# The order in which the attention phase visits the sixteen query row blocks of each of its two groups

A Trainium2 kernel in raw Bass, reviewed for correctness before it was run.

## The reference

~~~python
import numpy as np
import jax
import jax.numpy as jnp
def _softmax(x, axis=-1):
    return jax.nn.softmax(x, axis=axis)
def _gelu(x):
    return jax.nn.gelu(x, approximate=True)
def _silu(x):
    return jax.nn.silu(x)
def _sigmoid(x):
    return jax.nn.sigmoid(x)
def _layernorm(x, axis=-1, eps=1e-05):
    m = jnp.mean(x, axis=axis, keepdims=True)
    v = jnp.var(x, axis=axis, keepdims=True)
    return (x - m) / jnp.sqrt(v + eps)
def _scatter_add(tgt, idx, src, axis=0):
    return tgt.at[idx].add(src)
def _segment_sum(src, seg, n):
    return jax.ops.segment_sum(src, seg, n)
kernel_name = 'mk_macaron_d1_jaxref_r4_947a31'
def setup_inputs(seed: int=0):
    np.random.seed(seed)
    _w = jnp.asarray
    def _L0_attn_setup():
        import jax, jax.numpy as jnp
        import numpy as np
        H = 32
        HKV = 8
        D = 1024
        HD = D // H
        S = 256
        MASK_OUT = 0.9
        MIN_REMAIN = 128
        THETA = 10000.0
        def rope_tables(seq_len, hd):
            inv_freq = 1.0 / THETA ** (jnp.arange(0, hd, 2, dtype=jnp.float32) / hd)
            t = jnp.arange(seq_len, dtype=jnp.float32)
            freqs = jnp.outer(t, inv_freq)
            emb = jnp.concatenate([freqs, freqs], axis=-1)
            return (jnp.cos(emb), jnp.sin(emb))
        def rotate_half(x):
            x1, x2 = jnp.split(x, 2, axis=-1)
            return jnp.concatenate([-x2, x1], axis=-1)
        def apply_rope(x, cos, sin):
            return x * cos + rotate_half(x) * sin
        key = jax.random.key(seed)
        k0, k1, k2, k3, k4 = jax.random.split(key, 5)
        hidden_states = jax.random.normal(k0, (1, S, D), jnp.float32)
        Wq = jax.random.normal(k1, (D, D), jnp.float32) * 0.02
        Wk = jax.random.normal(k2, (HKV * HD, D), jnp.float32) * 0.02
        Wv = jax.random.normal(k3, (HKV * HD, D), jnp.float32) * 0.02
        Wo = jax.random.normal(k4, (D, D), jnp.float32) * 0.02
        return {'hidden_states': hidden_states, 'Wq': Wq, 'Wk': Wk, 'Wv': Wv, 'Wo': Wo}
    _L0_attn_in = _L0_attn_setup()
    def _L0_ffn_setup():
        import jax, jax.numpy as jnp
        import numpy as np
        K_TOP = 8
        key = jax.random.key(seed)
        k1, k2, k3 = jax.random.split(key, 3)
        B, S, H, E = (4, 1024, 1024, 64)
        hidden_states = jax.random.normal(k1, (B, S, H), dtype=jnp.float32)
        router_weight = jax.random.normal(k2, (E, H), dtype=jnp.float32)
        router_bias = jnp.zeros((E,), dtype=jnp.float32)
        expert_bias = jax.random.normal(k3, (E, H), dtype=jnp.float32) * 0.1
        return {'hidden_states': hidden_states, 'router_weight': router_weight, 'router_bias': router_bias, 'expert_bias': expert_bias}
    _L0_ffn_in = _L0_ffn_setup()
    _d = {'L0_attn_hidden_states': _L0_attn_in['hidden_states'], 'L0_attn_Wq': _L0_attn_in['Wq'], 'L0_attn_Wk': _L0_attn_in['Wk'], 'L0_attn_Wv': _L0_attn_in['Wv'], 'L0_attn_Wo': _L0_attn_in['Wo'], 'L0_ffn_router_weight': _L0_ffn_in['router_weight'], 'L0_ffn_router_bias': _L0_ffn_in['router_bias'], 'L0_ffn_expert_bias': _L0_ffn_in['expert_bias']}
    _x0 = _d['L0_attn_hidden_states']
    _d['L0_attn_hidden_states'] = jax.random.normal(jax.random.fold_in(jax.random.key(seed), 1), (1, 2048, 1024), dtype=_x0.dtype)
    del _x0
    return _d
def reference(L0_attn_hidden_states, L0_attn_Wq, L0_attn_Wk, L0_attn_Wv, L0_attn_Wo, L0_ffn_router_weight, L0_ffn_router_bias, L0_ffn_expert_bias):
    def _L0_attn_ref(hidden_states, Wq, Wk, Wv, Wo):
        import jax, jax.numpy as jnp
        import numpy as np
        H = 32
        HKV = 8
        D = 1024
        HD = D // H
        S = 256
        MASK_OUT = 0.9
        MIN_REMAIN = 128
        THETA = 10000.0
        def rope_tables(seq_len, hd):
            inv_freq = 1.0 / THETA ** (jnp.arange(0, hd, 2, dtype=jnp.float32) / hd)
            t = jnp.arange(seq_len, dtype=jnp.float32)
            freqs = jnp.outer(t, inv_freq)
            emb = jnp.concatenate([freqs, freqs], axis=-1)
            return (jnp.cos(emb), jnp.sin(emb))
        def rotate_half(x):
            x1, x2 = jnp.split(x, 2, axis=-1)
            return jnp.concatenate([-x2, x1], axis=-1)
        def apply_rope(x, cos, sin):
            return x * cos + rotate_half(x) * sin
        B, Sq, Dm = hidden_states.shape
        dtype = hidden_states.dtype
        neg = jnp.finfo(dtype).min
        q = (hidden_states @ Wq.T).reshape(B, Sq, H, HD).transpose(0, 2, 1, 3)
        k = (hidden_states @ Wk.T).reshape(B, Sq, HKV, HD).transpose(0, 2, 1, 3)
        v = (hidden_states @ Wv.T).reshape(B, Sq, HKV, HD).transpose(0, 2, 1, 3)
        rep = H // HKV
        k = jnp.repeat(k, rep, axis=1)
        v = jnp.repeat(v, rep, axis=1)
        cos, sin = rope_tables(Sq, HD)
        qr = apply_rope(q, cos, sin)
        kr = apply_rope(k, cos, sin)
        draft = jnp.einsum('bhqd,bhkd->bhqk', qr, kr)
        qi = jnp.arange(Sq)
        ki = jnp.arange(Sq)
        causal_future = qi[:, None] < ki[None, :]
        draft = draft + jnp.where(causal_future, neg, jnp.asarray(0.0, dtype))
        num_remain = max(min(Sq, MIN_REMAIN), Sq - int(Sq * MASK_OUT))
        _, draft_indices = jax.lax.top_k(draft, num_remain)
        mask = jnp.full((B, H, Sq, Sq), neg, dtype)
        b_idx = jnp.arange(B)[:, None, None, None]
        h_idx = jnp.arange(H)[None, :, None, None]
        s_idx = jnp.arange(Sq)[None, None, :, None]
        mask = mask.at[b_idx, h_idx, s_idx, draft_indices].set(0.0)
        mask = jnp.where(causal_future[None, None, :, :], neg, mask)
        scores = jnp.einsum('bhqd,bhkd->bhqk', qr, kr) / np.sqrt(HD).astype(np.float32) + mask
        attn = jax.nn.softmax(scores, axis=-1)
        out = jnp.einsum('bhqk,bhkd->bhqd', attn, v)
        out = out.transpose(0, 2, 1, 3).reshape(B, Sq, Dm)
        return out @ Wo.T
    def _L0_ffn_ref(hidden_states, router_weight, router_bias, expert_bias):
        import jax, jax.numpy as jnp
        import numpy as np
        K_TOP = 8
        B, S, H = hidden_states.shape
        E = router_weight.shape[0]
        T = B * S
        flat = hidden_states.reshape(T, H)
        logits = jnp.einsum('th,eh->te', flat, router_weight) + router_bias
        scores = jax.nn.softmax(logits, axis=-1)
        topk_w, topk_idx = jax.lax.top_k(scores, K_TOP)
        w_sum = topk_w.sum(axis=-1, keepdims=True)
        w_dense = jnp.zeros((T, E), dtype=scores.dtype).at[jnp.arange(T)[:, None], topk_idx].add(topk_w)
        bias_mix = jnp.einsum('te,eh->th', w_dense, expert_bias)
        out = flat * w_sum + bias_mix
        return out.reshape(B, S, H)
    x = L0_attn_hidden_states
    x = x + 0.5 * _L0_ffn_ref(_layernorm(x, axis=-1), L0_ffn_router_weight, L0_ffn_router_bias, L0_ffn_expert_bias)
    x = x + _L0_attn_ref(_layernorm(x, axis=-1), L0_attn_Wq, L0_attn_Wk, L0_attn_Wv, L0_attn_Wo)
    x = x + 0.5 * _L0_ffn_ref(_layernorm(x, axis=-1), L0_ffn_router_weight, L0_ffn_router_bias, L0_ffn_expert_bias)
    return x
_drawn_inputs = setup_inputs
def setup_inputs(seed=0):
    import zlib
    import numpy as np
    out = dict(_drawn_inputs(seed))
    spreads = {'L0_ffn_router_bias': (0.0, 0.8)}
    factors = {'L0_attn_Wq': 2.863, 'L0_attn_Wk': 2.668}
    for name, (base, spread) in spreads.items():
        noise = np.random.default_rng([zlib.crc32(name.encode()), seed]).standard_normal(out[name].shape)
        drawn = base * np.exp(spread * noise) if base else spread * noise
        out[name] = jnp.asarray(drawn.astype(out[name].dtype))
    for name, factor in factors.items():
        out[name] = (out[name] * factor).astype(out[name].dtype)
    return out
~~~

## The kernel before

This version passed the check below.

Parts that the change does not touch are left out, as marked.

~~~python
from contextlib import ExitStack
import math
import numpy as np
import concourse.bass as bass
from concourse import mybir
ALU = mybir.AluOpType
ACT = mybir.ActivationFunctionType
AX = mybir.AxisListType
F32 = mybir.dt.float32
BF16 = mybir.dt.bfloat16
I32 = mybir.dt.int32
P = 128
S, D = 2048, 1024
H, HKV, HD = 32, 8, 32
REP = H // HKV
E, TOP = 64, 8
KEEP = max(min(S, 128), S - int(S * 0.9))
THETA = 10000.0
EPS = 1e-5
SCALE = float(np.float32(1.0) / np.sqrt(np.float32(HD)))
TILES = S // P
DC = D // P
QK = (H + HKV) * HD
QKC = QK // P
QKV = QK + HKV * HD
PARTS = 3
VW = HD + 1
BANK = 512
MASKED = -2.0 ** 124
OPEN = -2.0 ** 123
WINDOW = 7
(TAB_Z, TAB_SLOPE, TAB_K, TAB_COUNT, TAB_OPEN, TAB_INVN, TABS) = range(7)
ORDER = list(range(1, TILES, 2)) + list(range(TILES - 2, -1, -2))
U = 2
# ... lines 35 to 40 left out
def shape_constants():
# ... lines 42 to 62 left out
    steps = np.tile(np.concatenate([np.tile(np.arange(8), REP), np.tile(np.arange(1, 9), REP)]), (P, 1)).astype(np.float32)
# ... lines 64 to 144 left out
def interleave(parts):
    parts = list(parts)
    while parts:
        parts = [p for p in parts if next(p, "end") != "end"]
# ... lines 149 to 152 left out
def semaphores(nc, ctx, names, prefix):
    return {n: ctx.enter_context(nc.semaphore(f"{prefix}_{n}")) for n in names.split()}
# ... lines 155 to 166 left out
def ffn_buffers(nc, ctx, b, phase):
    sb = lambda n, s, d=F32: ctx.enter_context(nc.sbuf_tensor(f"{phase}_{n}", s, d))
# ... lines 169 to 188 left out
FFN_SEMS = "x bn var rstd xn xT xTcopy logits negmax expd mix mixT mixTcopy mixed x1 vchain pchain out "
def phase_a(nc, b, x_dram, dram):
    with ExitStack() as ctx:
        sb = lambda n, s, d=F32: ctx.enter_context(nc.sbuf_tensor(n, s, d))
# ... lines 193 to 232 left out
        with nc.Fori(0, TILES // U) as it, ExitStack() as ctx2:
            sm = semaphores(nc, ctx2, FFN_SEMS + "tabs x1out var2 rstd2 h hT hTcopy qkv cosd sind vcopy rot qkT "
                            "qkTcopy kk mom momsum y prod sums guess high left middle low deviation momcopy", "a")
            loaded = [ctx2.enter_context(nc.semaphore(f"a_load{t}")) for t in range(U)]
# ... lines 237 to 300 left out
                        act.wait_ge(sm["hT"], t + 1)
                        act.wait_ge(sm["logits"], t + 1)
                        copy_xT(nc, t, b, 4 * t + 2, sm["hTcopy"])
                        yield
                        act.wait_ge(sm["qkv"], t + 1)
                        act.wait_ge(sm["sind"], 3 * t + 3)
                        nc.scalar.activation(b.v_all[:, it * U + t, :, 0:HD],
                                             b.psum[:, 4 * t + 2, 256:512].rearrange("p (g d) -> p g d", g=HKV),
                                             ACT.Copy).then_inc(sm["vcopy"], 1)
                        yield
                        act.wait_ge(sm["qkT"], t + 1)
                        for j, c in enumerate((0, 4, 8)):
                            w = min(4, QKC - c)
                            nc.scalar.activation(qkT[:, t, c:c + w, :].rearrange("p c n -> p (c n)"),
                                                 b.psum[:, 4 * t + j, 0:w * P], ACT.Copy).then_inc(sm["qkTcopy"], 1)
                            nc.scalar.activation(parts[:, t, 0, c:c + w, :].rearrange("p c n -> p (c n)"),
                                                 b.psum[:, 4 * t + j, 0:w * P], ACT.Copy).then_inc(sm["high"], 1)
                        yield
                        act.wait_ge(sm["left"], t + 1)
                        nc.scalar.activation(flat(parts[:, t, 1, :, :]), flat(left[:, t, :, :]), ACT.Copy)\
                            .then_inc(sm["middle"], 1)
                        yield
                    interleave(tile(t) for t in range(U))
                @block.gpsimd
                def _(pool):
                    b.plink = plink = linker(pool, sm["pchain"])
                    def tile(t):
                        rstd_pool(nc, pool, t, sm["var"], t + 1, sm["rstd"], b)
                        yield
                        pool.wait_ge(sm["xn"], t + 1)
                        rstd_pool(nc, pool, t, sm["var2"], t + 1, sm["rstd2"], b)
                        yield
                        pool.wait_ge(sm["rot"], t + 1)
                        for r in range(REP):
                            nc.gpsimd.tensor_copy(krep[:, t, :, r, :], qk[:, t, H:, :])
                        nc.gpsimd.tensor_copy(k1[:, t, :, 0:HD], qk[:, t, H:, :]).then_inc(sm["kk"], 1)
                        yield
                        pool.wait_ge(sm["deviation"], t + 1)
                        mean, sq, t0, sl = (gs[:, t, j, :] for j in range(4))
                        col = lambda c: tab[:, t, c:c + 1]
                        plink(nc.gpsimd.tensor_scalar(t0, sq, col(TAB_Z), None, ALU.mult))
                        plink(nc.gpsimd.tensor_tensor(t0, t0, mean, ALU.add))
                        plink(nc.gpsimd.tensor_scalar(t0, t0, col(TAB_OPEN), None, ALU.add))
                        plink(nc.gpsimd.tensor_scalar(sl, sq, col(TAB_SLOPE), None, ALU.mult))
                        nc.gpsimd.tensor_copy(b.t_all[:, it * U + t, :], t0)
                        nc.gpsimd.tensor_copy(b.slope_all[:, it * U + t, :], sl).then_inc(sm["guess"], 1)
                        yield
                    interleave(tile(t) for t in range(U))
                @block.vector
                def _(dve):
                    link = linker(dve, sm["vchain"])
                    def tile(t):
                        dve.wait_ge(loaded[t], 48)
                        yield from ffn_vector(nc, dve, link, t, sm, b)
                        dve.wait_ge(sm["x1"], t + 1)
                        for j in range(2):
                            last = nc.vector.bn_stats(b.stats[:, t, j * 6:j * 6 + 6],
                                                      b.x[:, t, j * BANK:(j + 1) * BANK])
                            if j:
                                link(last)
                        nc.vector.bn_aggr(b.mv[:, t, :], b.stats[:, t, :]).then_inc(sm["var2"], 1)
                        yield
                        dve.wait_ge(sm["rstd2"], t + 1)
                        dve.wait_ge(sm["xT"], t + 1)
                        nc.vector.tensor_scalar(b.xn[:, t, :], b.x[:, t, :], b.mv[:, t, 0:1], b.rstd[:, t, 0:1],
                                                ALU.subtract, ALU.mult).then_inc(sm["h"], 1)
                        yield
                        dve.wait_ge(sm["qkv"], t + 1)
                        proj = bank2(b.psum, 4 * t, QK).rearrange("p (h d) -> p h d", d=HD)
                        lo, hi = slice(0, HD // 2), slice(HD // 2, HD)
                        cos = rope[:, t:t + 1, 0:HD].broadcast_to([P, H + HKV, HD])
                        sin = rope[:, t:t + 1, HD:2 * HD]
                        nc.vector.tensor_tensor(qk[:, t, :, :], proj, cos, ALU.mult).then_inc(sm["sind"], 1)
                        nc.vector.tensor_tensor(rot[:, t, :, lo], proj[:, :, hi],
                                                sin[:, :, lo].broadcast_to([P, H + HKV, HD // 2]),
                                                ALU.mult).then_inc(sm["sind"], 1)
                        nc.vector.tensor_tensor(rot[:, t, :, hi], proj[:, :, lo],
                                                sin[:, :, hi].broadcast_to([P, H + HKV, HD // 2]),
                                                ALU.mult).then_inc(sm["sind"], 1)
                        dve.wait_ge(sm["sind"], 3 * t + 3)
                        nc.vector.tensor_tensor(qk[:, t, :, :], qk[:, t, :, :], rot[:, t, :, :],
                                                ALU.add).then_inc(sm["rot"], 1)
                        yield
                        dve.wait_ge(sm["high"], 3 * t + 3)
                        nc.vector.tensor_tensor(flat(left[:, t, :, :]), flat(qkT[:, t, :, :]),
                                                flat(parts[:, t, 0, :, :]), ALU.subtract).then_inc(sm["left"], 1)
                        yield
                        dve.wait_ge(sm["middle"], t + 1)
                        nc.vector.tensor_tensor(flat(parts[:, t, 2, :, :]), flat(left[:, t, :, :]),
                                                flat(parts[:, t, 1, :, :]), ALU.subtract).then_inc(sm["low"], 1)
                        dve.wait_ge(sm["mom"], t + 1)
                        if t:
                            dve.wait_ge(sm["momsum"], t)
                        nc.vector.tensor_tensor(moments[:, t, :, :], moments[:, 1 - t, :, :],
                                                b.psum[:, 4 * t + 3, 0:HKV * VW].rearrange("p (g d) -> p g d", g=HKV),
                                                ALU.add).then_inc(sm["momsum"], 1)
                        dve.wait_ge(sm["momsum"], t + 1)
                        nc.vector.tensor_copy(moments16[:, t, :, :], moments[:, t, :, :]).then_inc(sm["momcopy"], 1)
                        yield
                        dve.wait_ge(sm["y"], t + 1)
                        for r in range(REP):
                            y = b.psum[:, 4 * t + r, 0:HKV * VW].rearrange("p (g d) -> p g d", g=HKV)
                            copied = nc.vector.tensor_copy(sums[:, t, 1, r::REP], y[:, :, HD])
                            last = nc.vector.tensor_tensor(prod[:, t, r::REP, :], y[:, :, 0:HD], qk[:, t, r:H:REP, :],
                                                           ALU.mult)
                        copied.then_inc(sm["sums"], 1)
                        link(last)
                        link(nc.vector.tensor_reduce(sums[:, t, 0, :], prod[:, t, :, :], AX.X, ALU.add))
                        dve.wait_ge(sm["sums"], t + 1)
                        e2, s1 = sums[:, t, 0, :], sums[:, t, 1, :]
                        mean, sq, var, half = (gs[:, t, j, :] for j in range(4))
                        n = tab[:, t, TAB_INVN:TAB_INVN + 1]
                        link(nc.vector.tensor_scalar(mean, s1, n, None, ALU.mult))
                        link(nc.vector.tensor_tensor(sq, mean, mean, ALU.mult))
                        link(nc.vector.scalar_tensor_tensor(var, e2, n, sq, ALU.mult, ALU.subtract))
                        link(nc.vector.tensor_scalar(var, var, 1e-30, None, ALU.max))
                        link(nc.vector.tensor_scalar(sq.bitcast(I32), var.bitcast(I32), 0.5, float(0x1FBD0000),
                                                     ALU.mult, ALU.add))
                        for last in (False, True):
                            link(nc.vector.reciprocal(half, sq))
                            link(nc.vector.tensor_tensor(half, half, var, ALU.mult))
                            link(nc.vector.tensor_tensor(half, half, sq, ALU.add))
                            step = nc.vector.tensor_scalar(sq, half, 0.5, None, ALU.mult)
                            if last:
                                step.then_inc(sm["deviation"], 1)
                            else:
                                link(step)
                        yield
                    interleave(tile(t) for t in range(U))
            clear(nc, [*sm.values(), *loaded])
def phase_c(nc, b, dram, out):
    with ExitStack() as ctx:
        sb = lambda n, s, d=F32: ctx.enter_context(nc.sbuf_tensor(n, s, d))
        ffn_buffers(nc, ctx, b, "c")
        wo = sb("wo", [P, DC, D])
        su = semaphores(nc, ctx, "w", "sc")
        with nc.Block() as block:
            @block.sync
            def _(sp):
                sp.dma_start(wo[:, :, :], dram["wo"].rearrange("(c p) n -> p c n", p=P)).then_inc(su["w"], 16)
                load_router(sp, b, dram, su["w"])
                sp.wait_ge(su["w"], 4 * 16)
        with nc.Fori(0, TILES // U) as it, ExitStack() as ctx2:
            sm = semaphores(nc, ctx2, FFN_SEMS + "aT aTcopy proj xsum", "c")
            loaded = [ctx2.enter_context(nc.semaphore(f"c_load{t}")) for t in range(U)]
            with nc.Block() as block:
                @block.sync
                def _(sp):
                    for t in range(U):
                        rows = bass.ds((it * U + t) * P, P)
                        sp.dma_start(b.xn[:, t, :], dram["attn"][rows, :]).then_inc(loaded[t], 16)
                        sp.dma_start(b.x[:, t, :], dram["x1"][rows, :]).then_inc(loaded[t], 16)
                    for t in range(U):
                        rows = bass.ds((it * U + t) * P, P)
                        sp.wait_ge(sm["x1"], t + 1)
                        sp.dma_start(out[rows, :], b.x[:, t, :]).then_inc(sm["out"], 16)
                    sp.wait_ge(sm["out"], 16 * U)
                @block.tensor
                def _(pe):
                    def tile(t):
                        transpose8(nc, pe, t, loaded[t], 32, b, 4 * t + 2, sm["aT"])
                        yield
                        pe.wait_ge(sm["aTcopy"], 2 * t + 2)
                        for c in range(DC):
                            for j in range(2):
                                last = nc.tensor.matmul(b.psum[:, 4 * t + j, :], b.xT[:, t, c, :],
                                                        wo[:, c, j * BANK:(j + 1) * BANK],
                                                        start=(c == 0), stop=(c == DC - 1))
                        last.then_inc(sm["proj"], 1)
                        yield
                        yield from ffn_tensor(nc, pe, t, sm, b)
                    interleave(tile(t) for t in range(U))
                @block.scalar
                def _(act):
                    def tile(t):
                        act.wait_ge(sm["aT"], t + 1)
                        copy_xT(nc, t, b, 4 * t + 2, sm["aTcopy"])
                        yield
                        act.wait_ge(sm["proj"], t + 1)
                        yield from ffn_scalar(nc, act, t, sm, b)
                    interleave(tile(t) for t in range(U))
                @block.gpsimd
                def _(pool):
                    b.plink = linker(pool, sm["pchain"])
                    def tile(t):
                        rstd_pool(nc, pool, t, sm["var"], t + 1, sm["rstd"], b)
                        yield
                    interleave(tile(t) for t in range(U))
                @block.vector
                def _(dve):
                    link = linker(dve, sm["vchain"])
                    def tile(t):
                        dve.wait_ge(loaded[t], 32)
                        dve.wait_ge(sm["proj"], t + 1)
                        link(nc.vector.tensor_tensor(b.x[:, t, :], b.x[:, t, :], bank2(b.psum, 4 * t), ALU.add))
                        yield
                        yield from ffn_vector(nc, dve, link, t, sm, b)
                    interleave(tile(t) for t in range(U))
            clear(nc, [*sm.values(), *loaded])
GROUPS = 2
ORDER = list(range(TILES)) + list(range(TILES - 1, -1, -1))
GROUP = [0] * TILES + [1] * TILES
PLACES = len(ORDER)
def uses_of_slots():
    return [(p, h, c, min(2 * BANK, P * (i + 1) - 2 * BANK * c))
            for p, i in enumerate(ORDER) for h in range(REP) for c in range(-(-P * (i + 1) // (2 * BANK)))]
QUAD = 32
AMONG = 0.2
TURNED = (4, 5, 7)
LAG = 2
NEXT_SCORES = 0.8
SCALAR_STEPS = ("exp0 exp1 first0 first1 first2 first3 diff0 diff1 exp2 exp3 diff2 diff3 "
                "second0 second1 second2 second3 third0 third1 third2 third3")
COPYING = 11
ONE_BITS = 0x3F800000
Q_ROWS = ((0, 0, 1, 1), (0, 2, 1, 2))
K_ROWS = ((0, 1, 0, 1), (2, 0, 2, 1))
def phase_b(nc, b, dram):
    uses = uses_of_slots()
    evacuated = {}
    for n, (p, h, c, w) in enumerate(uses):
        evacuated[p, h] = n + 1
    chosen = [sum(i > 0 for i in ORDER[:p]) for p in range(PLACES + 1)]
    chunks = [-(-P * (i + 1) // (2 * BANK)) for i in ORDER]
    blocks_before = [sum(ORDER[q] + 1 for q in range(p)) for p in range(PLACES + 1)]
    with ExitStack() as ctx:
        sb = lambda n, s, d=F32: ctx.enter_context(nc.sbuf_tensor(n, s, d))
        q_sb = sb("q_sb", [P, 2, 2, REP, P], BF16)
        k_sb = sb("k_sb", [P, 2, TILES, P], BF16)
        v_sb = sb("v_sb", [P, TILES, GROUPS, VW])
        tg = sb("tg", [P, TILES, GROUPS * REP])
        slg = sb("slg", [P, TILES, GROUPS * REP])
        sc = sb("sc", [P, 3, REP, S])
        ex = sb("ex", [P, REP, S])
        keys = sb("keys", [P, 2, S])
        nt3 = sb("nt3", [P, 2, REP])
        junk = sb("junk", [P, 2, S], BF16)
        passed = sb("passed", [P, S], BF16)
        pT = sb("pT", [P, 4, REP * P])
        mx = sb("mx", [P, 3, 2, REP])
        nmx = sb("nmx", [P, 2, REP])
        sgn = sb("sgn", [P, 2, 3, REP])
        tt = sb("tt", [P, 2, 4, REP])
        dd = sb("dd", [P, 2, 3, REP])
        pw = sb("pw_b", [P, 8, REP])
        cnt = sb("cnt", [P, 2, REP])
        d = sb("d", [P, REP])
        js = sb("js", [P, 6, REP])
        sel = sb("sel", [P, 2, REP, 8])
        dirn = sb("dirn", [P, REP], I32)
        flip = sb("flip", [P, REP], I32)
        near = sb("near", [P, REP, 8])
        pick = sb("pick", [P, 2, REP, 8])
        dk = sb("dk", [P, 2, REP])
        gap = sb("gap", [P, 4, REP])
        bad = sb("bad", [P, QUAD])
        badT = sb("badT", [P, QUAD])
        quads = sb("quads", [P, P // QUAD])
        heads_bad = sb("heads_bad", [QUAD, QUAD])
        heads_row = sb("heads_row", [QUAD, QUAD])
        rec = sb("rec", [P, 2, REP])
        o_sb = sb("o_sb", [P, 2, REP, HD])
        fb = sb("fb", [P, 8])
        fbi = sb("fbi", [P, 8], I32)
        psum = b.psum
        def slot(n):
            return bank2(psum, 2 * (n % 2))
        def width(p):
            return P * (ORDER[p] + 1)
        def wide(x):
            return x.rearrange("p (h o) -> p h o", o=1).broadcast_to([P, REP, 8])
        def share(p, low, high):
            nb = ORDER[p] + 1
            return range(round(nb * low), round(nb * high))
        def heads_of(p):
            return slice(GROUP[p] * REP, (GROUP[p] + 1) * REP)
        with nc.Fori(0, HKV // GROUPS) as it, ExitStack() as ctx2:
            sm = semaphores(nc, ctx2, "k vt s evac nmx t1 t2 t3 expd nt3 diff key vchain pchain dist thr sel prob pT "
                            "pTcopy pv norm junk", "b")
            loaded = [ctx2.enter_context(nc.semaphore(f"b_q{n}")) for n in range(2)]
            written = [ctx2.enter_context(nc.semaphore(f"b_written{n}")) for n in range(2)]
            with nc.Block() as block:
                def store(sp, p):
                    sp.wait_ge(sm["norm"], p + 1)
                    sp.dma_start(dram["attn"][ORDER[p] * P:(ORDER[p] + 1) * P, bass.ds((it * GROUPS + GROUP[p]) * P, P)],
                                 o_sb[:, p % 2, :, :].rearrange("p h d -> p (h d)")).then_inc(written[p % 2], 16)
                @block.sync
                def _(sp):
                    parts = dram["qk_parts"]
                    def load_q(p):
                        if p >= 2:
                            sp.wait_ge(sm["s"], evacuated[p - 2, REP - 1])
                        for m in range(2):
                            for r in range(4):
                                sp.dma_start(q_sb[r * HD:(r + 1) * HD, p % 2, m, :, :],
                                             parts[Q_ROWS[m][r], ORDER[p], :, bass.ds((it * GROUPS + GROUP[p]) * REP, REP), :])\
                                    .then_inc(loaded[p % 2], 16)
                    def load_k(group):
                        for m in range(2):
                            for r in range(4):
                                sp.dma_start(k_sb[r * HD:(r + 1) * HD, m, :, :],
                                             parts[K_ROWS[m][r], :, :, bass.ds(it * GROUPS + (group + H), 1), :]
                                             .rearrange("t d o s -> d t (o s)")).then_inc(sm["k"], 16)
                    load_q(0)
                    load_k(0)
                    load_q(1)
                    for p in range(PLACES):
                        if p + 1 < PLACES and GROUP[p + 1] != GROUP[p]:
                            sp.wait_ge(sm["s"], evacuated[p, REP - 1])
                            load_k(GROUP[p + 1])
                        if p + 2 < PLACES:
                            load_q(p + 2)
                        if p >= 3:
                            store(sp, p - 3)
                    for p in range(PLACES - 3, PLACES):
                        store(sp, p)
                    for w in written:
                        sp.wait_ge(w, 16 * PLACES // 2)
                @block.tensor
                def _(pe):
                    def scores(p, h):
                        if h == 0:
                            if p == 0 or GROUP[p] != GROUP[p - 1]:
                                pe.wait_ge(sm["k"], 16 * 8 * (GROUP[p] + 1))
                            pe.wait_ge(loaded[p % 2], 16 * 8 * (p // 2 + 1))
                        for n, (pp, hh, c, w) in enumerate(uses):
                            if (pp, hh) != (p, h):
                                continue
                            if n >= 2:
                                pe.wait_ge(sm["evac"], n - 1)
                            for j in range(0, w, BANK):
                                wj = min(BANK, w - j)
                                col = c * 2 * BANK + j
                                diag = col + wj == width(p)
                                for m in range(2):
                                    last = nc.tensor.matmul(slot(n)[:, j:j + wj], q_sb[:, p % 2, m, h, :],
                                                            flat(k_sb[:, m, :, :])[:, col:col + wj],
                                                            start=(m == 0), stop=(m == 1 and not diag))
                                if diag:
                                    last = nc.tensor.matmul(slot(n)[:, j + wj - P:j + wj], b.eye16[:, :],
                                                            b.future16[:, :], start=False, stop=True)
                            last.then_inc(sm["s"], 1)
                    def turn(p, kb):
                        n = blocks_before[p] + kb
                        if n >= 3:
                            pe.wait_ge(sm["pTcopy"], n - 2)
                        for h in range(REP):
                            last = nc.tensor.transpose(psum[:, TURNED[n % 3], h * P:(h + 1) * P],
                                                       sc[:, p % 3, h, kb * P:(kb + 1) * P], b.eye[:, :])
                        last.then_inc(sm["pT"], 1)
                    def product(p, kb):
                        n = blocks_before[p] + kb
                        pe.wait_ge(sm["pTcopy"], n + 1)
                        if kb == 0 and p == 0:
                            pe.wait_ge(sm["vt"], 3)
                        if kb == 0 and p:
                            pe.wait_ge(sm["norm"], p)
                        for h in range(REP):
                            last = nc.tensor.matmul(psum[:, 6, h * VW:(h + 1) * VW],
                                                    pT[:, n % 4, h * P:(h + 1) * P], v_sb[:, kb, GROUP[p], :],
                                                    start=(kb == 0 and h == 0), stop=(kb == ORDER[p]),
                                                    skip_group_check=True)
                        last.then_inc(sm["pv"], 1)
                    def values(p, blocks):
                        for kb in blocks:
                            turn(p, kb)
                            if kb >= LAG:
                                product(p, kb - LAG)
                    for p in range(PLACES + 2):
                        for h in range(REP):
                            if p < PLACES and (h or p == 0):
                                scores(p, h)
                            if p >= 2:
                                if h == 0:
                                    pe.wait_ge(sm["prob"], REP * (p - 1))
                                values(p - 2, share(p - 2, AMONG * h / REP, AMONG * (h + 1) / REP))
                        if p >= 2:
                            values(p - 2, share(p - 2, AMONG, NEXT_SCORES))
                        if p + 1 < PLACES:
                            scores(p + 1, 0)
                        if p >= 2:
                            values(p - 2, share(p - 2, NEXT_SCORES, 1))
                            for kb in range(max(ORDER[p - 2] + 1 - LAG, 0), ORDER[p - 2] + 1):
                                product(p - 2, kb)
                @block.scalar
                def _(act):
                    signs = [0]
                    act.wait_ge(sm["vt"], 1)
                    def count(p, h, k, t):
                        n = signs[0]
                        signs[0] += 1
                        if n >= 2:
                            act.wait_ge(sm["junk"], n - 1)
                        w = width(p)
                        nc.scalar.activation(junk[:, n % 2, 0:w], sc[:, p % 3, h, 0:w], ACT.Sign, bias=t, scale=-1.0,
                                             accum_out=sgn[:, p % 2, k, h:h + 1]).then_inc(sm["junk"], 1)
                    def exponential(p, h):
                        if h == 0:
                            act.wait_ge(sm["nmx"], p + 1)
                        if p:
                            act.wait_ge(sm["prob"], REP * (p - 1) + h + 1)
# ... lines 702 to 725 left out
                    for p in range(PLACES + 2):
                        new = p < PLACES and ORDER[p]
                        steps = SCALAR_STEPS.split()
                        last_first = steps.index(f"first{REP - 1}")
                        for n, step in enumerate(steps):
                            kind, h = step[:-1], int(step[-1])
                            if kind == "exp" and 1 <= p <= PLACES:
                                exponential(p - 1, h)
                            elif kind == "diff" and 1 <= p <= PLACES and ORDER[p - 1]:
                                difference(p - 1, h)
                            elif kind == "first":
                                if new:
                                    act.wait_ge(sm["evac"], evacuated[p, h])
                                    count(p, h, 0, tg[:, ORDER[p], GROUP[p] * REP + h:GROUP[p] * REP + h + 1])
                                copies(p - 2, AMONG * h / REP, AMONG * (h + 1) / REP)
                            elif kind in ("second", "third") and new:
# ... lines 742 to 750 left out
                def _(pool):
# ... lines 752 to 759 left out
                    def update(p, k, done):
                        i = ORDER[p]
                        before = tg[:, i, heads_of(p)] if k == 0 else tt[:, p % 2, k - 1, :]
                        dist = dd[:, p % 2, k, :]
# ... lines 764 to 812 left out
                    for p in range(PLACES + 1):
                        if p < PLACES:
# ... lines 815 to 817 left out
                            gp.tensor_scalar(nmx[:, p % 2, :], mx[:, p % 3, chunks[p] - 1, :], -SCALE, None,
                                             ALU.mult).then_inc(sm["nmx"], 1)
                        new = p < PLACES and ORDER[p]
                        if new:
                            if p >= 2 and chosen[p - 1]:
# ... lines 823 to 825 left out
                            update(p, 0, sm["t1"])
                        if p and ORDER[p - 1]:
                            selectors(p - 1)
                        if new:
# ... lines 830 to 834 left out
                def _(dve):
# ... lines 836 to 858 left out
                    def select(p):
                        i, w = ORDER[p], width(p)
                        t3 = tt[:, p % 2, 2, :]
                        kt = b.tab[:, i, TAB_K:TAB_K + 1]
# ... lines 863 to 899 left out
                    def fall_back(p):
                        i, w = ORDER[p], width(p)
                        kt = b.tab[:, i, TAB_K:TAB_K + 1]
                        link(v.transpose(badT[:, :], bad[:, :]))
# ... lines 904 to 950 left out
                    def probabilities(p):
                        w = width(p)
                        for h in range(REP):
                            dve.wait_ge(sm["expd"], REP * p + h + 1)
                            thr = tt[:, p % 2, 3, h:h + 1] if ORDER[p] else b.tab[:, 0, TAB_OPEN:TAB_OPEN + 1]
                            s = sc[:, p % 3, h, 0:w]
                            v.scalar_tensor_tensor(s, s, thr, ex[:, h, 0:w], ALU.is_ge, ALU.mult)\
                                .then_inc(sm["prob"], 1)
                        if ORDER[p]:
                            v.memset(fb[:, 6:7], 0.0).then_inc(sm["thr"], 1)
                    def normalise(p):
# ... lines 962 to 969 left out
                    for p in range(PLACES + 2):
# ... lines 971 to 975 left out
                        if 1 <= p <= PLACES:
                            if ORDER[p - 1]:
                                for h in range(REP):
                                    count(p - 1, h)
                            if ORDER[p - 1]:
                                select(p - 1)
                                fall_back(p - 1)
# ... lines 983 to 985 left out
def build(nc, x, out, dram):
    with ExitStack() as ctx:
        sb = lambda n, s, d=F32: ctx.enter_context(nc.sbuf_tensor(n, s, d))
        for name, shape in (("x1", (S, D)), ("attn", (S, D))):
            dram[name] = nc.dram_tensor(f"scratch_{name}", shape, F32, kind="Internal").ap()
        dram["qk_parts"] = nc.dram_tensor("scratch_qk_parts", (PARTS, TILES, HD, H + HKV, P), BF16, kind="Internal").ap()
        b = Names()
        b.psum = ctx.enter_context(nc.psum_tensor("banks", [P, 8, BANK], F32))
        b.eye = sb("eye", [P, P])
        b.steps = sb("steps", [P, 2 * REP * 8])
        b.tab = sb("tab", [P, TILES, TABS])
        b.eye16 = sb("eye16", [P, P], BF16)
        b.future16 = sb("future16", [P, P], BF16)
# ... lines 999 to 1001 left out
        b.tiny = sb("tiny", [P, 1])
        b.v_all = sb("v_all", [P, TILES, HKV, VW])
        b.t_all = sb("t_all", [P, TILES, H])
        b.slope_all = sb("slope_all", [P, TILES, H])
        phase_a(nc, b, x, dram)
        phase_b(nc, b, dram)
        phase_c(nc, b, dram, out)
def kernel(**inputs):
# ... lines 1010 to 1023 left out
    dram = {n: nc.dram_tensor(f"in_{n}", a.shape, F32, kind="ExternalInput").ap() for n, a in arrays.items()}
    out = nc.dram_tensor("out", (S, D), F32, kind="ExternalOutput").ap()
# ... lines 1026 to 1029 left out
~~~

## The change

The attention phase visits 32 places per loop trip, namely sixteen query row blocks for each of two key/value groups. Causal width grows with the block index, so the new order alternates a short block with one eight blocks longer (0, 8, 1, 9, … 7, 15) and repeats this for the second group. This mixes one-chunk and two-chunk score rows, so that the three-place software pipeline carries a more even load. Everything else follows from tables derived from `ORDER`.

~~~diff
--- before.py
+++ after.py
@@ -497,9 +497,9 @@
                         yield from ffn_vector(nc, dve, link, t, sm, b)
                     interleave(tile(t) for t in range(U))
             clear(nc, [*sm.values(), *loaded])
 GROUPS = 2
-ORDER = list(range(TILES)) + list(range(TILES - 1, -1, -1))
+ORDER = [i for a in range(TILES // 2) for i in (a, a + TILES // 2)] * 2
 GROUP = [0] * TILES + [1] * TILES
 PLACES = len(ORDER)
 def uses_of_slots():
     return [(p, h, c, min(2 * BANK, P * (i + 1) - 2 * BANK * c))
~~~

## The check

The check is the build for the chip, then a run in the instruction-level simulator with its race detector on. The run must end, and the outputs must be finite and agree with the reference within bounds. The ways it can end:

A. it passes
B. a data race: two accesses to the same memory (SBUF, PSUM or DRAM) that nothing orders, a PSUM bank conflict among them
C. a semaphore race: a wait that different increments can meet, or an increment or clear that is not ordered with a wait and can change what the wait sees
D. deadlock or hang: instructions wait on each other for ever, whether the build finds the cycle, the simulator stops, or the run times out
E. NaN or inf turns up in an output or on the way
F. wrong values: finite, but they differ from the reference by more than the check allows
G. a read of memory that was never written or still holds another tile's data, or an access out of bounds
H. the build refuses the kernel: no space, an operand or instruction that the hardware rules do not allow, or a check of the builder such as low-precision accumulation
I. the chip stops the program with an error

## The review, before the run

The set of blocks is the same as before: 0 to 15, twice. Totals of `uses`, transposes, products, sign counts and DMAs per trip therefore do not change. What changes is which sizes are neighbours, that block 0 now sits at places 0 and 16 (it was at 0 and 31), and that the last place is block 15.

**Block 0 in mid-stream.** This block skips selection. `chosen` is 15 at indices 16 and 17, and 30 at index 32.
- At p=16, `new` is false. The pool still runs `selectors(15)`, and ACT still runs `difference(15, h)` and its copies. The old order did the same at p=31.
- At p=17 the pool passes `if p >= 2 and chosen[p - 1]` with 15, so places up to 15 are finished before parity 1 of `tt` is reused.
- At p=18, `chosen[17]` is also 15. That covers place 14, the last user of parity 0.
- `probabilities(16)` takes its threshold from `b.tab[:, 0, TAB_OPEN:TAB_OPEN + 1]` and adds nothing to `thr`.
- `nmx` is incremented at every place, matching `act.wait_ge(sm["nmx"], p + 1)`.

**Last place now chosen.** At p=32, `new = p < PLACES and ORDER[p]` short-circuits. `if p and ORDER[p - 1]`, `1 <= p <= PLACES and ORDER[p - 1]` and the vector loop's `if 1 <= p <= PLACES` all serve place 31. `chosen` and `blocks_before` have 33 entries, so index 32 exists.

**Score slots.** Chunks now alternate 1, 2, 1, 2. `slot(n)` and `pe.wait_ge(sm["evac"], n - 1)` follow the global use number, and `sm["s"]` rises once per use. `scores(p + 1, 0)` with two chunks needs all of place p evacuated. The old 7-to-8 step and the long stretch already needed that. Nothing visible makes those evacuations depend on later PE work.

**q and k.** `load_q` waits for `evacuated[p - 2, REP - 1]`. `load_k(1)` waits for place 15's last scores, and place 16 waits for `k` at 256. None of this depends on block size.

**Transposes and products.** Banks 4, 5 and 7 and the four `pT` buffers rotate on n = `blocks_before[p] + kb`. A turn needs copy n-3, and a product needs its own copy. PE and ACT split blocks with `share`, which depends only on that place's own block count. Every count from 1 to 16 was exercised before. With one block (place 16), PE turns it before 0.8 and multiplies it in the closing loop.

**Bank 6.** `start=(kb == 0 and h == 0)` opens the bank once per place. As the Trainium skill's "PSUM — Partial Sum Buffer" page states, a first matmul clears the written bits of the whole bank on the 32-partition quadrants it writes, here all four. The other heads' columns therefore overwrite at kb=0 and add afterwards. `pe.wait_ge(sm["norm"], p)` protects the previous place's result.

**Uninitialised or stale reads.** The visible reads stop at `0:w`. In the first trip the old ascending first half left the bytes beyond each width never written or still holding another tile's data, so an overread would already have shown. The descending half covered stale wider data.

**Output.** `store` writes rows of `ORDER[p]` and columns of `GROUP[p]`, and each pair occurs once per trip. `o_sb` and `written` rotate on p, 16 stores per semaphore, matching `16 * PLACES // 2`.

**Numerics.** Each row block is computed from the same data with the same instructions, so values should match those of the old order.

**Least trusted.** The waits inside the elided bodies (`update`, `selectors`, `difference`, vector `count`, `select`) deserve the least trust. Under the old order `chosen[p] + 1` equalled p for every chosen place. A wait that hard-coded p would have passed then, but from p=17 on it would ask for one place's worth too many and hang. The general `chosen` table and its use in the pool loop argue against this.

A 0.87, B 0.03, C 0.01, D 0.05, E 0.005, F 0.015, G 0.01, H 0.005, I 0.005.

Forecast: A

## The result

The version passed the check.

## An earlier try

An earlier version of this change was refused by the build:

~~~text
AssertionError: ran out of SBUF while allocating tensor pT (dt.float32[128, 4, 512]); need 8192B, have 7008B (base=222336, top=229344)
  line 1026, in kernel: build(nc, dram["x"], out, dram)
  line 1007, in build: phase_b(nc, b, dram)
  line 539, in phase_b: pT = sb("pT", [P, 4, REP * P])
  line 527, in <lambda>: sb = lambda n, s, d=F32: ctx.enter_context(nc.sbuf_tensor(n, s, d))
~~~

From that version to this one:

~~~diff
--- before.py
+++ after.py
@@ -491,21 +491,21 @@
                     link = linker(dve, sm["vchain"])
                     def tile(t):
                         dve.wait_ge(loaded[t], 32)
                         dve.wait_ge(sm["proj"], t + 1)
                         link(nc.vector.tensor_tensor(b.x[:, t, :], b.x[:, t, :], bank2(b.psum, 4 * t), ALU.add))
                         yield
                         yield from ffn_vector(nc, dve, link, t, sm, b)
                     interleave(tile(t) for t in range(U))
             clear(nc, [*sm.values(), *loaded])
-GROUPS = 4
-ORDER = [*range(TILES), *reversed(range(TILES))] * (GROUPS // 2)
-GROUP = [group for group in range(GROUPS) for tile in range(TILES)]
+GROUPS = 2
+ORDER = [i for a in range(TILES // 2) for i in (a, a + TILES // 2)] * 2
+GROUP = [0] * TILES + [1] * TILES
 PLACES = len(ORDER)
 def uses_of_slots():
     return [(p, h, c, min(2 * BANK, P * (i + 1) - 2 * BANK * c))
             for p, i in enumerate(ORDER) for h in range(REP) for c in range(-(-P * (i + 1) // (2 * BANK)))]
 QUAD = 32
 AMONG = 0.2
 TURNED = (4, 5, 7)
 LAG = 2
 NEXT_SCORES = 0.8
~~~

## Why

The change permutes which row block sits at which place and edits no line that allocates, loops or issues an instruction. It holds because the visible waits are derived from `ORDER` or count places regardless of size.

**Space.** The earlier try decides this point. With `GROUPS = 4` the build stopped at `pT` with "need 8192B, have 7008B". Three tiles before `pT` scale with `GROUPS`: `v_sb` (2112 B per partition for each group), `tg` and `slg` (256 B each). Going back to two groups frees 2 × 2624 = 5248 B. `pT` then starts at 217088 and leaves 4064 B. The tiles after it need about 3.1 KB by their shapes, if the allocator packs them. `ORDER` and `PLACES` size no tile shown, so reordering costs nothing. The refused version never reached the simulator and says nothing about its order.

**Score slots.** Blocks 0 to 7 have one 1024-column chunk and blocks 8 to 15 have two, so each half makes 8·4 + 8·8 = 96 uses. `pe.wait_ge(sm["evac"], n - 1)` protects the two slots by running use number. The early `scores(p + 1, 0)` needs at most two slots, hence only evacuations of places up to p. A wait computed from a fixed number of chunks per place would break under either order, since both mix the two sizes.

**Key reload.** `sp.wait_ge(sm["s"], evacuated[p, REP - 1])` at place 15 is 96 in both orders. PE then waits for 16·8·2 = 256 on `k`. If the two groups were interleaved instead of kept in halves, `GROUP[p + 1] != GROUP[p]` would fire more than once, and the `GROUP[p] + 1` target would not count those reloads.

**Block 0 at place 16.** This is the real novelty: an unselected place with chosen places on both sides. The one increment of `thr` shown stands under `if ORDER[p]:`, and `chosen` counts the same places. `chosen[16]` and `chosen[17]` are both 15, and `chosen[32]` is 30. A wait that used p − 1 in place of `chosen[p]` would agree with it under the old order for p from 1 to 31; under the new order it would ask for one increment too many from p = 17 on. The final place is now selected, and the loops run to `range(PLACES + 1)` or `range(PLACES + 2)`, so its later stages still execute.

**Transposes and products.** `blocks_before[p] + kb` numbers the blocks, so the waits on `pTcopy` follow any order. Bank 6 is reopened at each place by `start=(kb == 0 and h == 0)`, after `pe.wait_ge(sm["norm"], p)` from place 1 on. With one block, the closing loop's `max(ORDER[p - 2] + 1 - LAG, 0)` still gives kb = 0.

**Stores.** Thirty-two places give sixteen stores on each `written` semaphore, matching `16 * PLACES // 2`. Each (block, group) pair occurs once per trip.

**Not settled.** The evacuation into `sc[:, p % 3, …]` and the waits in `update`, `selectors`, `difference`, vector `count` and `select` are left out above. The pass shows they tolerate this order, but not by which line. No version with a guard removed was run. Nothing shown says whether the mixed order is faster.

## On a chip

The pass covers the build, the simulated instructions and the race detector; no chip run or timing is shown, so any gain from alternating short and long blocks is not run. The Trainium skill's page "TensorE: Matmul & The Clock Gate" says that idle gaps of about 3.4 µs drop the array to half clock, so the effect of the new order on PE stalls needs a profile.

## The review in hindsight

The forecast was right. The deciding step was to find where block 0 lands. It moved from place 31 to place 16, and the review worked out `chosen` there: 15 at indices 16 and 17, and 30 at index 32. It also saw that under the old order a hard-coded place count would have passed unnoticed, and it put its least trust in the bodies left out above.

One closure was missing. The review gave the build refusal a small chance without a line on SBUF. The answer was in the code: `v_sb`, `tg` and `slg` are sized by `GROUPS`, which the change leaves at 2, and no tile shown uses `ORDER` or `PLACES`. The earlier try shows that space was the tight resource, since doubling `GROUPS` failed at `pT`.

The score-slot paragraph made the count that matters, that `scores(p + 1, 0)` with two chunks needs all of place p evacuated. The old step from block 7 to block 8 needed the same and supports it.

## What to carry to other kernels

When a change reorders the work of a pipeline, list the irregular items, here a block that skips a stage, and recompute each derived count on both sides of their new positions. A wait that counts places less a fixed number and one that counts only the selected places can agree under the old order and part under the new one. Check separately whether the schedule's constants also size buffers: `GROUPS` did, and doubling it ran out of SBUF, while reordering `ORDER` cost no space.
